# A change to a kernel

A Trainium2 kernel in raw Bass. Each change is traced through the code before it is run; then its result is given, and at the end why.

## The inputs

The reference program's inputs, by name, type and shape:

~~~text
x: float32 [16, 128, 160, 160]
L0_conv_proj_w: float32 [64, 128]
L0_conv_dw1_w3: float32 [64, 1, 3, 3]
L0_conv_dw1_b3: float32 [64]
L0_conv_dw1_w5: float32 [64, 1, 5, 5]
L0_conv_dw1_b5: float32 [64]
L0_conv_dw2_w7: float32 [64, 1, 7, 7]
L0_conv_dw2_b7: float32 [64]
L0_conv_dw2_w9: float32 [64, 1, 9, 9]
L0_conv_dw2_b9: float32 [64]
L0_conv_dw2_w11: float32 [64, 1, 11, 11]
L0_conv_dw2_b11: float32 [64]
L0_conv_att1_w: float32 [2, 64]
L0_conv_att1_b: float32 [2]
L0_conv_att2_w: float32 [3, 64]
L0_conv_att2_b: float32 [3]
L0_conv_sp_w: float32 [2, 2, 7, 7]
L0_conv_sp_b: float32 [2]
~~~

## The kernel

This version passes the check below. Parts that the changes do not touch are left out, as marked.

~~~python
from contextlib import ExitStack
import concourse.bass as bass
from concourse import mybir
ALU = mybir.AluOpType
ACT = mybir.ActivationFunctionType
AX = mybir.AxisListType
F32 = mybir.dt.float32
I32 = mybir.dt.int32
H = W = 160
PIX = H * W
C, C2 = 128, 64
K1 = (3, 5)
K2 = (7, 9, 11)
Q1 = 4
RIN1, ROUT1 = 32, 28
NB1 = 6
T1 = W // Q1
TO1 = T1 + 1
N1 = NB1 * TO1
J1 = 11
WB1 = 8 * RIN1
G = 4
NG = C2 // G
# ... lines 24 to 29 left out
RR, CC = 6, 10
PB = RR * CC
BR, BK = 9, 6
NPHS = (5, 4)
SL = 270
SLO = 243
TY, TJ = 23, 20
WS2 = 360
SHIFTS = ((0, 0), (-1, 0), (1, 0), (0, 1), (-1, 1), (1, 1))
NT = 27
NU2 = 5
ROWS2 = 18
# ... lines 42 to 52 stand in the diff
    with ctx:
        def sb(name, shape, dt=F32):
            return ctx.enter_context(nc.sbuf_tensor(name, shape, dt))
        def sem(name):
            return ctx.enter_context(nc.semaphore(name))
        def dram(name, shape, dt=F32):
            return nc.dram_tensor(name, shape, dt).ap()
        pad1_d = dram("pad1_d", (2 * C2 * J1, 64))
        padsp_d = dram("padsp_d", (28, 128))
# ... lines 62 to 68 stand in the diff
        strip_d = dram("strip_d", (3, BK, 54, 30 * C2))
        map1_d = dram("map1_d", (B, 2, 168, W))
        map2_d = dram("map2_d", (B, 2, 168, W))
        gate_d = dram("gate_d", (B, 168, W))
        X = sb("X", [128, NB1, TO1, C2])
        L = sb("L", [128, SL * C2])
        RX = sb("RX", [128, 15680])
        RA, RE, RO, RS = RX[:, 0:5120], RX[:, 5120:10240], RX[:, 10240:15360], RX[:, 15360:15680]
        xsb = [t.rearrange("p (i w) -> p i w", w=W) for t in (RE, RO)]
        w2t = [RA[:, 720 * j:720 * j + 720].rearrange("p (c z) -> p c z", c=2) for j in range(4)]
        binf = [RA[:, 2880 + 1080 * q:2880 + 1080 * q + 1080] for q in range(2)]
        xc = [RA[:, 512 * q:512 * q + 512] for q in range(XCR)]
# ... lines 81 to 91 stand in the diff
        Lc = L[:, :].rearrange("p (n c) -> p n c", c=C2)
# ... lines 93 to 101 stand in the diff
        wn1 = sb("wn1", [C2, 34])
        projt = sb("projt", [C, C2])
        a1t = sb("a1t", [C2, 2])
# ... lines 105 to 109 left out
        bias1 = sb("bias1", [128, C2])
# ... lines 111 to 119 left out
        tab2 = L[0:C2, 0:3 * TJ * TY * CC].rearrange("p (v j y u) -> p v j y u", v=3, j=TJ, y=TY)
        pad2 = L[0:C2, 13800:13800 + 3 * TY * 29].rearrange("p (v y z) -> p v y z", v=3, y=TY)
        pad1 = L[0:C2, 15801:15801 + 2 * J1 * 64].rearrange("p (v j z) -> p v j z", v=2, j=J1)
        padsp = RA[0:1, 0:28 * 128].rearrange("p (r z) -> p r z", z=128)
        btile = RA[0:C2, 3584:3584 + 3 * WS2].rearrange("p (v z) -> p v z", v=3)
        spw = RA[0:1, 4664:4664 + 196]
        wnat = RS[0:C2, 0:285]
        psA = [ctx.enter_context(nc.psum_tensor(f"psA{i}", [128, 512], F32)) for i in range(2)]
        psB = [ctx.enter_context(nc.psum_tensor(f"psB{i}", [128, 512], F32)) for i in range(2)]
        psC = [ctx.enter_context(nc.psum_tensor(f"psC{i}", [128, 512], F32)) for i in range(4)]
        waits_met = sem("waits_met")
        s_wnat = sem("s_wnat")
# ... lines 132 to 141 stand in the diff
        psum_set = sem("psum_set")
        ident_zero = sem("ident_zero")
# ... lines 144 to 156 left out
        idx_moved = sem("idx_moved")
# ... lines 158 to 164 stand in the diff
        nat1_ready = sem("nat1_ready")
        map1_stored = sem("map1_stored")
        att1_stored = sem("att1_stored")
# ... lines 168 to 182 left out
        sig_done = sem("sig_done")
        gate_sum = sem("gate_sum")
        gate_stored = sem("gate_stored")
        g1_loaded = sem("g1_loaded")
# ... lines 187 to 192 left out
        f2_add = sem("f2_add")
# ... lines 194 to 196 left out
        xa_loaded = [sem(f"xa_loaded{i}") for i in range(3)]
        pr_ready = sem("pr_ready")
        f1_mm = sem("f1_mm")
        f1_add = sem("f1_add")
# ... lines 201 to 206 stand in the diff
                return
            eng.wait_ge(s, value)
        def wait_alone(eng, s, value):
            if isinstance(value, int) and value <= 0:
                return
            eng.wait_ge(s, value)
            eng.sem_inc(waits_met)
        def repeat(eng, lo, hi, body, written=0):
            for i in range(lo, min(lo + written, hi)):
                body(i)
            if lo + written < hi:
                with eng.Fori(lo + written, hi) as i:
                    body(i)
        class Turn:
            def __init__(self, s):
                fixed = isinstance(s, int)
# ... lines 223 to 229 stand in the diff
        def samples(eng, body):
            for s in range(4):
# ... lines 232 to 238 stand in the diff
        def view(ap, offset, dims):
# ... lines 240 to 245 stand in the diff
            return X2[u % 2] * m + (32 * (u // 2 + 1) if u < 4 else 80)
# ... lines 247 to 250 left out
        def _(sp):
            with nc.allow_non_contiguous_dma(reason="small weights, once"):
# ... lines 253 to 264 left out
                for v in range(2):
                    sp.dma_start(b1n[:, v:v + 1], bass.AP(b1[v].tensor, 0, [[1, C2], [1, 1]])).then_inc(s_wnat, 16)
                for v in range(3):
                    sp.dma_start(b2n[:, v:v + 1], bass.AP(b2[v].tensor, 0, [[1, C2], [1, 1]])).then_inc(s_wnat, 16)
                sp.dma_start(attb[:, 0:2], bass.AP(att1_b.tensor, 0, [[2, 1], [1, 2]])).then_inc(s_wnat, 16)
                sp.dma_start(attb[:, 2:5], bass.AP(att2_b.tensor, 0, [[3, 1], [1, 3]])).then_inc(s_wnat, 16)
# ... lines 271 to 290 stand in the diff
                        src = bass.AP(tab2_d.tensor, (v * C2 * TJ + CC * dc) * TY * CC + (5 - rr) * CC,
                                      [[TY * CC, CC], [TJ * TY * CC, C2], [1, 180]])
                        sp.dma_start(w2_d[v, CC * rr:CC * rr + CC, :, 180 * dc:180 * dc + 180], src).then_inc(s_tables, 16)
            def store_map2(m):
                for mm in range(2):
# ... lines 296 to 302 stand in the diff
                                         bass.AP(map1_d.tensor, m * (2 * 168 * W) + k * 168 * W, [[W, 48], [SPB * W, 4], [1, W]])
                                         ).then_inc(min_loaded, 16)
                    for cg in range(2):
                        for k in range(3):
                            n = 10 if (cg, k) == (1, 2) else 30
                            dst = bass.AP(map2_d.tensor, m * (2 * 168 * W) + (mm * 168 + 3) * W + 90 * cg + 30 * k,
                                          [[18 * W, BR], [W, 18], [1, n]])
                            src = Mt[k:NT:3, mm, 540 * cg:540 * cg + 540].rearrange("p (r j) -> p r j", j=30)[:, :, 0:n]
# ... lines 311 to 346 left out
            def store_att1(s):
                wait_alone(sp, conv1_evac, 32 * (s + 1))
                for b in range(NB1):
                    n = min(ROUT1, H - ROUT1 * b)
                    for k in range(Q1):
                        t0, j = (1 if k < 2 else 0), (k + 2) % 4
                        dst = bass.AP(nat_d.tensor, s * (PIX * C2) + (ROUT1 * b * W + j) * C2, [[W * C2, n], [Q1 * C2, T1], [1, C2]])
                        sp.dma_start(dst, X[32 * k:32 * k + n, b, t0:t0 + T1, :]).then_inc(att1_stored, 16)
# ... lines 355 to 361 stand in the diff
                        d0 = p * BK * 54 * 1920 + p0 * 1920
                        f0 = s * (PIX * C2) + (p + 3 * p0) * W * C2
                        for do, fo, strips, run in ((54 * 1920, 15 * C2, 4, 1920), (15 * C2, 0, 1, 960), (5 * 54 * 1920, 135 * C2, 1, 1600)):
                            mid = [[54 * 1920, strips]] if strips > 1 else []
                            mid2 = [[1920, strips]] if strips > 1 else []
                            sp.dma_start(bass.AP(strip_d.tensor, d0 + do, [[1920, n]] + mid + [[1, run]]),
                                         bass.AP(nat_d.tensor, f0 + fo, [[3 * W * C2, n]] + mid2 + [[1, run]])).then_inc(strip_stored, 16)
            def load_g1(m):
                wait_alone(sp, pr_ready, 16 * m)
                sp.dma_start(G1[:, :, :, :].rearrange("p u r j -> p (u r) j"),
                             bass.AP(gate_d.tensor, m * (168 * W), [[10, PX1], [800, 32], [1, 10]])).then_inc(g1_loaded, 16)
            def turn(t):
                s, m = t.s, t.m
                if t.two:
                    store_map2(m)
                    load_maps(m)
                    load_gate(m)
# ... lines 379 to 384 stand in the diff
                        store_xf(m, u)
                        if t.conv2:
# ... lines 387 to 392 left out
                elif t.conv2:
                    sp.wait_ge(s_ones, 1)
                    wait_alone(sp, strip_stored, SST * s)
                    for bc in range(BK):
# ... lines 397 to 435 stand in the diff
                    wait_alone(pool, conv1_mm, 32 * s)
                    wait_alone(pool, out2_stored[0], X2[0] * (s - 2))
                elif b == 1:
                    wait_alone(pool, out2_stored[1], X2[1] * (s - 2))
                    for q in range(3):
                        wait_alone(pool, out1_stored[q], 32 * XA[q] * (s - 3))
# ... lines 442 to 447 left out
            def zero_rows(s, b):
                jb = s * NB1 + b
                if b == 0:
                    wait_alone(pool, conv1_mm, 32 * s)
# ... lines 452 to 455 left out
                rows = slice(0, 2) if b == 0 else slice(H - (ROUT1 * b - 2), RIN1)
                nc.gpsimd.memset(xsb[b % 2][:, rows, :], 0.0).then_inc(x_zeroed, 1)
# ... lines 458 to 473 stand in the diff
            def store_map1(s):
                wait_alone(pool, nat1_ready, s + 1)
                for m in range(2):
                    v = nat1[64 + 32 * m:64 + 32 * m + 28, :].rearrange("p (b w) -> p b w", w=W)
                    d = map1_d[s, m, 3:3 + 140, :].rearrange("(b i) w -> i b w", i=ROUT1)
# ... lines 479 to 526 stand in the diff
                    wait_alone(pool, w2_doubled, 32 * k + 4)
                if t.next:
# ... lines 529 to 539 stand in the diff
            samples(pool, turn)
# ... lines 541 to 557 stand in the diff
                nc.scalar.activation(xc[f % XCR], psA[f % 2][:, :], ACT.Identity).then_inc(xc_ready, 1)
            def evac_proj(s, f, n):
                b, k = divmod(f, NF)
                act.wait_ge(turn_mm, n + 1)
                dst = X[:, b, 0:T1, :].rearrange("p (v t) c -> p t v c", v=2)[:, 4 * k:4 * k + 4, :, :]
                nc.scalar.activation(dst, psB[f % 2][:, :].rearrange("p (t v c) -> p t v c", t=4, v=2),
                                     ACT.Identity).then_inc(proj_evac, 1)
# ... lines 565 to 571 stand in the diff
                for f in range(1, NFS):
# ... lines 573 to 589 stand in the diff
                for hf in range(2):
# ... lines 591 to 594 left out
                    ins.then_inc(sig_done, 1)
# ... lines 596 to 610 left out
            def turn(t):
# ... lines 612 to 614 left out
                if t.two:
                    sigmoids(m)
                if t.new:
# ... lines 618 to 640 stand in the diff
                        last = 2 if t.new else 1
# ... lines 642 to 662 left out
        def _(pe):
# ... lines 664 to 709 left out
            def route(t):
# ... lines 711 to 719 left out
                for n, (o, m, rhs) in enumerate(((32, 2, a1t), (40, 3, a2t), (48, 3, a2t))):
                    ins = nc.tensor.matmul(psA[0][0:1, o:o + m], pooled[:, n:n + 1], rhs[:, :], start=True, stop=True)
# ... lines 722 to 740 stand in the diff
                wait_alone(pe, min_steps, 3 * (m + 1))
                for kw in range(7):
                    ins = nc.tensor.matmul(psB[hf][0:104, 0:320], wsp[0:112, kw, 0:104], minc[0:112, 2 * hf:2 * hf + 2, kw:kw + W],
                                           start=(kw == 0), stop=(kw == 6))
                ins.then_inc(sp_mm, 1)
            def turn_gate(m):
                wait_alone(pe, sig_done, 2 * (m + 1))
# ... lines 748 to 764 left out
            def finish1(n, u):
                pe.wait_ge(pr_ready, 16 * n + u + 1)
                for hb in range(2):
# ... lines 768 to 774 stand in the diff
                wait_alone(pe, bin_ready, 16 * k + g + 1)
                src = binf[q].rearrange("p (c f k b) -> p c f k b", c=G, f=5, k=BK)
                for p in range(2):
                    wait_alone(pe, w2_doubled, 32 * k + 4 * h + 2 * q + p + 1)
                    wait_alone(pe, conv2_evac, k * 32 + 2 * g + p - 1)
                    for ch in range(2):
                        for n, (dr, dc) in enumerate(SHIFTS):
                            a, b = max(0, -dr), min(BR, BR - dr)
                            z = 180 * dc + 60 * (1 - dr)
                            for r in range(2):
                                nf = NPHS[r]
                                for cg in range(2):
                                    kk = 3 - (dc if cg == 1 else 0)
                                    o = psC[2 * p + r][64 * cg:64 * cg + PB, ch * nf * 27:(ch + 1) * nf * 27].rearrange(
                                        "p (f k b) -> p f k b", f=nf, k=3)
                                    rows = slice(64 * r, 64 * r + PB + 1)
                                    ins = nc.tensor.matmul(o[:, :, 0:kk, a:b], w2t[2 * q + p][rows, ch, z:z + PB],
                                                           src[rows, 2 * p + ch, 0:nf, 3 * cg + dc:3 * cg + dc + kk, a + dr:b + dr],
                                                           start=(n == 0), stop=(n == 5), skip_group_check=True)
                    ins.then_inc(conv2_mm, 1)
            def turn(t):
# ... lines 796 to 801 left out
                else:
# ... lines 803 to 816 stand in the diff
                                if halves == 0 and pieces > 0:
                                    wait_alone(pe, g2_ready, m + 1)
                                if pieces == 0:
                                    wait_alone(pe, sig_done, 2 * (m + 1))
# ... lines 821 to 830 left out
                if t.conv2:
                    if isinstance(s, int) and s == 1:
                        pe.wait_ge(psum_set, 1)
                    wait_alone(pe, map2_evac, 6 * (s - 1))
# ... lines 835 to 841 stand in the diff
            for t in psC:
                ins = nc.vector.memset(t[:, :], 1.0)
            ins.then_inc(psum_set, 1)
            dve.wait_ge(s_memset, 1)
# ... lines 846 to 952 left out
            def spread1(s):
                dve.wait_ge(red1_steps, s + 1)
                wait_alone(dve, map1_stored, 64 * s)
                for m in range(2):
                    a = M1[:, m, :].rearrange("p (b t) -> p b t", t=TO1)
                    d = nat1[64 + 32 * m:64 + 32 * m + ROUT1, :].rearrange("p (b t k) -> p b t k", b=NB1, k=Q1)
                    for k in range(Q1):
# ... lines 960 to 973 stand in the diff
            def spread2(m):
# ... lines 975 to 1018 left out
            def finish2(m, u):
# ... lines 1020 to 1022 left out
                for t9 in range(9):
# ... lines 1024 to 1039 left out
                    ins.then_inc(f2_add, 1)
            def gate1(n, u):
                q = u % 2
# ... lines 1043 to 1049 stand in the diff
                dve.wait_ge(xa_loaded[u % 3], xa_count(n, u))
# ... lines 1051 to 1057 stand in the diff
                if t.two:
                    spread2(m)
# ... lines 1060 to 1064 left out
                if t.new:
                    take_x(s, NB1 - 1)
                    stats_total(s)
                    route_means(s)
# ... lines 1069 to 1080 stand in the diff
                                gate1(n, u + 2)
                        if what != "f1" and t.two:
                            if what == "gt":
# ... lines 1084 to 1089 stand in the diff
                                if u < NU2 - 2:
                                    gate2(m, u + 2)
                if t.new:
                    reduce1(s)
# ... lines 1094 to 1104 stand in the diff
            samples(dve, turn)
# ... lines 1106 to 1127 left out
~~~

## The check

Each version is built for the chip and then run in the instruction-level simulator with its race detector on. The run must end, and the outputs must be finite and agree with the reference within bounds. A version can fail by a data race, a semaphore race, a deadlock, NaN or inf, wrong values, a read of memory that it has not written, or a refusal by the build. The simulator fills memory that was never written with NaN and refuses most reads of bytes that still belong to an earlier tile.

## Change 1, to the kernel above

~~~diff
--- before.py
+++ after.py
@@ -42,11 +42,16 @@
 NU1 = 16
 PX1 = 80
 SPB = 40
+W1B = 5
 MEAN_STEPS, ROUTE_STEPS = 17, 30
 AFTER = {0: (("f1", 0),), 1: (("gt", 0), ("f1", 1)), 2: (("f2", 0), ("f1", 2)), 3: (("f2", 1), ("f1", 3)),
          4: (("f2", 2), ("f1", 4)), 5: (("f2", 3), ("f1", 5)), 6: (("f2", 4), ("f1", 6)),
          7: (("f1", 7),), 8: (("f1", 8),), 9: (("f1", 9),), 10: (("f1", 10),),
          11: (("f1", 11),), 12: (("f1", 12), ("f1", 13)), 13: (("f1", 14),), 14: (("f1", 15),), 15: ()}
+AFTER_LAST = {0: (("gt", 0), ("f1", 0), ("f2", 0)), 1: (("f1", 1), ("f1", 2), ("f2", 1)), 2: (("f1", 3), ("f1", 4), ("f2", 2)),
+              3: (("f1", 5), ("f1", 6), ("f2", 3)), 4: (("f1", 7), ("f1", 8), ("f2", 4))}
+AFTER_LAST.update({g: (("f1", g + 4),) for g in range(5, 12)})
+AFTER_LAST.update({g: () for g in range(12, 16)})
 def conv_block(nc, x, proj_w, w1, b1, w2, b2, att1_w, att1_b, att2_w, att2_b, sp_w, sp_b, out):
     B = x.shape[0]
     ctx = ExitStack()
@@ -62,7 +67,6 @@
         band1_d = dram("band1_d", (RIN1, 2, C2, J1 * 32))
         bandsp_d = dram("bandsp_d", (48, 28, 64))
         tab2_d = dram("tab2_d", (3, C2, TJ, TY * CC))
-        w1_d = dram("w1_d", (2, 128, C2, WB1))
         w2_d = dram("w2_d", (3, 64, C2, WS2))
         bias_d = dram("bias_d", (2, C2))
         nat_d = dram("nat_d", (B, H, W, C2))
@@ -81,11 +85,14 @@
         Mt = RA[0:NT, 1536:3696].rearrange("p (m z) -> p m z", m=2)
         nat1 = RA[:, 1536:2496]
         m1 = RA[:, 3696:4336].rearrange("p (b w) -> p b w", b=4)
-        at = [RA[0:PX1, 1280 * q:1280 * q + 1280].rearrange("p (r j c) -> p r j c", r=2, j=10) for q in range(2)]
-        pr = [RA[0:PX1, 2560 + 1280 * q:2560 + 1280 * q + 1280] for q in range(2)]
+        Xf = X[:, :, :, :].rearrange("p b t c -> p (b t c)")
+        at = [[t[0:PX1, 1280 * q:1280 * q + 1280].rearrange("p (r j c) -> p r j c", r=2, j=10) for q in range(2)] for t in (RA, Xf)]
+        pr = [[t[0:PX1, 2560 + 1280 * q:2560 + 1280 * q + 1280] for q in range(2)] for t in (RA, Xf)]
         xf = [RE[:, 0:ROWS2 * W], RO[:, 0:ROWS2 * W]]
-        w1t = [RE[:, 2880 + 1024 * q:2880 + 1024 * q + 1024].rearrange("p (c z) -> p c z", c=G) for q in range(2)]
-        xa = [RX[:, 13120 + 800 * q:13120 + 800 * q + 800] for q in range(3)]
+        MM = sb("MM", [128, 1464])
+        w1t = [t.rearrange("p (c z) -> p c z", c=2) for t in [RE[:, 2880 + 704 * j:2880 + 704 * j + 704] for j in range(3)]
+               + [MM[:, 704 * j:704 * j + 704] for j in range(2)]]
+        xa = [[t[:, 800 * q:800 * q + 800] for q in range(3)] for t in (RX[:, 13120:15520], Xf[:, 5120:7520])]
         sg = RO[64:64 + SPB, 0:1280].rearrange("p (o n) -> p o n", o=2)
         Gt = RO[0:NT, 0:1080]
         Gp = RO[0:NT, 1080:2232].rearrange("p (f z) -> p f z", f=9)
@@ -93,9 +100,9 @@
         ident = sb("ident", [128, 128])
         wsp = sb("wsp", [128, 7, 128])
         minc = sb("minc", [128, 4, W + 6])
-        M1 = sb("M1", [128, 2, N1])
-        M2 = sb("M2", [128, 2, SLO])
-        M2a = sb("M2a", [128, 2, SLO])
+        M1 = MM[:, 0:492].rearrange("p (m z) -> p m z", m=2)
+        M2 = MM[:, 492:978].rearrange("p (m z) -> p m z", m=2)
+        M2a = MM[:, 978:1464].rearrange("p (m z) -> p m z", m=2)
         mask = sb("mask", [32, 18])
         G1 = sb("G1", [PX1, NU1, 2, 10])
         G2s = sb("G2s", [128, SL])
@@ -132,10 +139,12 @@
         s_memset = sem("s_memset")
         s_zeroed = sem("s_zeroed")
         s_pad = sem("s_pad")
-        s_pad_d = sem("s_pad_d")
+        pad1_stored = sem("pad1_stored")
+        pads_stored = sem("pads_stored")
+        tab2_stored = sem("tab2_stored")
+        s_band1 = sem("s_band1")
         s_band = sem("s_band")
         s_tables = sem("s_tables")
-        s_w1 = sem("s_w1")
         s_wsp = sem("s_wsp")
         s_ones = sem("s_ones")
         pad2_done = sem("pad2_done")
@@ -158,7 +167,9 @@
         idx_ready = sem("idx_ready")
         idx_taken = sem("idx_taken")
         bias_loaded = sem("bias_loaded")
-        w1_loaded = [sem(f"w1_loaded{i}") for i in range(2)]
+        w1_loaded = [sem(f"w1_loaded{i}") for i in range(W1B)]
+        w1_steps = sem("w1_steps")
+        w1_ready = sem("w1_ready")
         conv1_mm = sem("conv1_mm")
         conv1_evac = sem("conv1_evac")
         red1_steps = sem("red1_steps")
@@ -201,6 +212,7 @@
         out1_stored = [sem(f"out1_stored{i}") for i in range(3)]
         X2 = (32 + 32 + 16, 32 + 32)
         XA = (6, 5, 5)
+        NZ = 10
         ST1, SST, LND, MP2 = 16 * 24, 16 * 18, 16 * 24, 16 * 12
         def wait(eng, s, value):
             if isinstance(value, int) and value <= 0:
@@ -223,7 +235,11 @@
                 self.s, self.m, self.n, self.k = s, s - 2, s - 3, s - 1
                 self.new = not fixed or s < B
                 self.two = not fixed or 2 <= s <= B + 1
-                self.one = not fixed or 3 <= s <= B + 2
+                self.one = not fixed or 3 <= s <= B + 1
+                if fixed and s == B + 1:
+                    self.n = B - 1
+                self.also = fixed and s == B
+                self.after = AFTER_LAST if fixed and s == B + 1 else AFTER
                 self.conv2 = not fixed or 1 <= s <= B
                 self.next = not fixed or s + 1 < B
                 self.first = 1 if fixed and s <= 1 else 0
@@ -232,7 +248,7 @@
                 body(Turn(s))
             with eng.Fori(4, B - 1) as s:
                 body(Turn(s))
-            for s in range(B - 1, B + 3):
+            for s in range(B - 1, B + 2):
                 body(Turn(s))
         def neg_step(ap, count):
             return bass.AP(ap.tensor, ap.offset, [list(ap.ap[0]), [-1, count]])
@@ -240,6 +256,10 @@
             return bass.AP(ap.tensor, ap.offset + offset, [list(ap.ap[0])] + [list(d) for d in dims])
         def wait_x(eng, s, b):
             eng.wait_ge(x_loaded[b % 2], 16 * (3 * s + b // 2 + 1))
+        def w1_count(s, pair):
+            return 16 * ((7 if pair % W1B < 2 else 6) * s + pair // W1B + 1)
+        def late(n):
+            return 1 if isinstance(n, int) and n >= B - 3 else 0
         def xa_count(n, u):
             return 32 * (XA[u % 3] * n + u // 3 + 1)
         def xf_count(m, u):
@@ -271,20 +291,19 @@
                 sp.dma_start(spbt[:, :], bass.AP(sp_b.tensor, 0, [[0, 128], [1, 2]])).then_inc(s_wnat, 16)
                 for v in range(2):
                     sp.dma_start(bias_d[v:v + 1, :], bass.AP(b1[v].tensor, 0, [[C2, 1], [1, C2]])).then_inc(s_wnat, 16)
-            def expand(band, pad, rows, n, width):
+            def expand(band, pad, rows, n, width, done):
                 sp.dma_start(bass.AP(band.tensor, 0, [[width, n], [n * width, rows], [1, width]]),
-                             bass.AP(pad.tensor, width - 1, [[2 * width, n], [-1, rows], [1, width]])).then_inc(s_band, 16)
-            sp.wait_ge(s_pad_d, 16 * 7)
-            expand(band1_d, pad1_d, RIN1, 2 * C2 * J1, 32)
-            expand(bandsp_d, padsp_d, 48, 28, 64)
-            sp.wait_ge(s_band, 32)
-            for v in range(2):
-                for k in range(Q1):
-                    sp.dma_start(w1_d[v, 32 * k:32 * k + 32, :, :], band1_d[:, v, :, (3 - k) * 32:(3 - k) * 32 + WB1]).then_inc(s_w1, 16)
-            sp.wait_ge(s_memset, 1)
+                             bass.AP(pad.tensor, width - 1, [[2 * width, n], [-1, rows], [1, width]])).then_inc(done, 16)
+            sp.wait_ge(pad1_stored, 16)
+            expand(band1_d, pad1_d, RIN1, 2 * C2 * J1, 32, s_band1)
+            sp.wait_ge(pads_stored, 16 * 5)
+            expand(bandsp_d, padsp_d, 48, 28, 64, s_band)
+            sp.wait_ge(s_band, 16)
+            sp.wait_ge(s_memset, 2)
             for i in range(2):
                 sp.dma_start(wsp[64 * i:64 * i + 48, :, :].rearrange("p k (o z) -> p (k o) z", o=2),
                              bandsp_d[:, 14 * i:14 * i + 14, :]).then_inc(s_wsp, 16)
+            sp.wait_ge(tab2_stored, 16)
             for v in range(3):
                 for rr in range(RR):
                     for dc in range(2):
@@ -296,7 +315,7 @@
                     wait_alone(sp, map2_evac, 6 * m + 3 * mm + 3)
                     if mm == 0:
                         if isinstance(m, int) and m == 0:
-                            sp.wait_ge(s_zeroed, 16 * 6)
+                            sp.wait_ge(s_zeroed, 16 * NZ)
                         wait_alone(sp, map1_stored, 64 * (m + 1))
                         for k in range(2):
                             sp.dma_start(m1[64 * k:64 * k + 48, :, :],
@@ -355,7 +374,7 @@
             def make_strips(s):
                 wait_alone(sp, landed, LND * s)
                 if isinstance(s, int) and s == 0:
-                    sp.wait_ge(s_zeroed, 16 * 6)
+                    sp.wait_ge(s_zeroed, 16 * NZ)
                 wait_alone(sp, att1_stored, ST1 * (s + 1))
                 for p in range(3):
                     for p0, n in row_groups(p):
@@ -379,6 +398,8 @@
                     load_xf(m, 0)
                     wait_alone(sp, g2_mm, m + 1)
                     load_xf(m, 1)
+                    if not t.new and not t.conv2:
+                        load_g1(m)
                     if t.conv2:
                         wait_alone(sp, strip_stored, SST * s)
                     for u in range(NU2):
@@ -397,39 +418,34 @@
                         land(s - 1, bc)
                 if t.new:
                     store_att1(s)
-                if t.two:
+                if t.two and (t.new or t.conv2):
                     load_g1(m)
                 if t.new:
                     make_strips(s)
             samples(sp, turn)
             for q in range(2):
                 sp.wait_ge(out2_stored[q], X2[q] * B)
-            sp.wait_ge(s_w1, 16 * 8)
             sp.wait_ge(s_tables, 16 * 36)
             sp.wait_ge(g1_loaded, 16 * B)
         @block.gpsimd
         def _(pool):
-            nc.gpsimd.memset(X[:, :, :, :].rearrange("p b t c -> p (b t c)"), 0.0)
-            nc.gpsimd.memset(L[:, :], 1.0).then_inc(ident_zero, 1)
-            pool.wait_ge(ident_zero, 1)
             nc.gpsimd.memset(L[0:C2, 13800:17280], 0.0)
-            nc.gpsimd.memset(RA[0:C2, 0:4664], 0.0)
+            nc.gpsimd.memset(RA[0:C2, 0:4664], 0.0).then_inc(s_memset, 1)
+            nc.gpsimd.memset(minc[:, :, :], 0.0)
             nc.gpsimd.memset(RE[:, 0:2 * W], 0.0).then_inc(x_zeroed, 1)
             nc.gpsimd.memset(ident[:, :], 0.0).then_inc(ident_zero, 1)
             nc.gpsimd.memset(wsp[:, :, :], 0.0)
-            nc.gpsimd.memset(minc[:, :, :], 0.0)
             nc.gpsimd.memset(mask[:, :], 1.0)
             nc.gpsimd.memset(G2s[:, :], 1.0).then_inc(s_memset, 1)
-            pool.wait_ge(ident_zero, 2)
+            pool.wait_ge(ident_zero, 1)
             nc.gpsimd.affine_select(ident[:, :], ident[:, :], [[-1, 128]], ALU.not_equal, 1.0, base=0,
                                     channel_multiplier=1).then_inc(ident_ready, 1)
-            pool.wait_ge(s_memset, 1)
+            pool.wait_ge(s_memset, 2)
             nc.gpsimd.affine_select(mask[:, 16:18], mask[:, 16:18], [[0, 2]], ALU.is_ge, 0.0, base=23,
                                     channel_multiplier=-1).then_inc(s_memset, 1)
-            pool.wait_ge(s_memset, 2)
+            pool.wait_ge(s_memset, 3)
             pool.wait_ge(ident_ready, 1)
             pool.wait_ge(x_zeroed, 1)
-            Xf = X[:, :, :, :].rearrange("p b t c -> p (b t c)")
             def load_x(s, b):
                 jb = s * NB1 + b
                 if b == 0:
@@ -458,16 +474,22 @@
                 wait_alone(pool, x_zeroed, 2 * s + (1 if b == 0 else 2))
             load_x(0, 0)
             load_x(0, 1)
-            pool.dma_start(strip_d.rearrange("a b c d -> (a b c d)").rearrange("(p n) -> p n", p=128), Xf[:, 0:14580]).then_inc(s_zeroed, 16)
+            def zero(dst, parts, times, n):
+                pool.dma_start(dst, view(minc[0:parts, :, :], 0, [[0, times], [1, n]])).then_inc(s_zeroed, 16)
+            sd = strip_d.tensor
+            for half in range(2):
+                zero(bass.AP(sd, 480 * half, [[1920, 54], [BK * 54 * 1920, 3], [1, 480]]), 54, 3, 480)
+            zero(bass.AP(sd, 5 * 54 * 1920 + 1600, [[1920, 54], [BK * 54 * 1920, 3], [1, 320]]), 54, 3, 320)
+            for p in range(1, 3):
+                zero(bass.AP(sd, (p * BK * 54 + 53) * 1920, [[54 * 1920, BK], [480, 4], [1, 480]]), BK, 4, 480)
             for md in (map1_d, map2_d):
-                mv = md.rearrange("b m h w -> (b m) (h w)")
-                pool.dma_start(mv[:, 0:3 * W], Xf[0:2 * B, 0:3 * W]).then_inc(s_zeroed, 16)
-                pool.dma_start(mv[:, 163 * W:168 * W], Xf[0:2 * B, 0:5 * W]).then_inc(s_zeroed, 16)
-            gv = gate_d.rearrange("b h w -> b (h w)")
-            pool.dma_start(gv[:, 160 * W:168 * W], Xf[0:B, 0:8 * W]).then_inc(s_zeroed, 16)
-            pool.wait_ge(s_pad_d, 16 * 7)
-            nc.gpsimd.memset(L[0:C2, 0:17280], 1.0).then_inc(s_ones, 1)
-            pool.wait_ge(s_ones, 1)
+                zero(bass.AP(md.tensor, 0, [[168 * W, 2 * B], [240, 2], [1, 240]]), 2 * B, 2, 240)
+                zero(bass.AP(md.tensor, 163 * W, [[168 * W, 2 * B], [400, 2], [1, 400]]), 2 * B, 2, 400)
+            zero(bass.AP(gate_d.tensor, 160 * W, [[168 * W, B], [640, 2], [1, 640]]), B, 2, 640)
+            def set_ones():
+                pool.wait_ge(tab2_stored, 16)
+                nc.gpsimd.memset(L[:, :], 1.0).then_inc(s_ones, 1)
+                pool.wait_ge(s_ones, 1)
             def double_w2(k, h, j):
                 wait_alone(pool, w2_loaded[j], 16 * (k * 8 + h + 1))
                 nc.gpsimd.tensor_copy(w2t[j][64:128, :, :], w2t[j][0:64, :, :]).then_inc(w2_doubled, 1)
@@ -479,48 +501,56 @@
                     pool.dma_start(d, v[:, 0:5, :]).then_inc(map1_stored, 16)
                     pool.dma_start(map1_d[s, m, 143:163, :], v[0:20, 5, :]).then_inc(map1_stored, 16)
             def load_at(n, u):
-                pool.dma_start(at[u % 2].rearrange("p r j c -> p r (j c)"),
+                pool.dma_start(at[late(n)][u % 2].rearrange("p r j c -> p r (j c)"),
                                bass.AP(nat_d.tensor, n * (PIX * C2) + u * (10 * W * C2), [[10 * C2, PX1], [5 * W * C2, 2], [1, 640]])
                                ).then_inc(at_loaded[u % 2], 16)
             def load_xa(n, u):
                 for k in range(2):
                     src = bass.AP(x.tensor, n * (C * PIX) + u * (10 * W) + 5 * W * k, [[PIX, C2], [1, 800]])
-                    pool.dma_start(xa[u % 3][64 * k:64 * k + 64, :], src).then_inc(xa_loaded[u % 3], 16)
+                    pool.dma_start(xa[late(n)][u % 3][64 * k:64 * k + 64, :], src).then_inc(xa_loaded[u % 3], 16)
             def store_xa(n, u):
                 wait_alone(pool, f1_add, 32 * n + 2 * u + 2)
                 for k in range(2):
                     dst = bass.AP(out.tensor, n * (C * PIX) + u * (10 * W) + 5 * W * k, [[PIX, C2], [1, 800]])
-                    pool.dma_start(dst, xa[u % 3][64 * k:64 * k + 64, :]).then_inc(out1_stored[u % 3], 16)
-            def finish1(t):
-                s, m, n = t.s, t.m, t.n
+                    pool.dma_start(dst, xa[late(n)][u % 3][64 * k:64 * k + 64, :]).then_inc(out1_stored[u % 3], 16)
+            def begin1(t, n):
+                s, m = t.s, t.m
                 wait_alone(pool, f1_mm, 32 * n)
-                wait_alone(pool, map1_stored, 64 * min(s, B) if isinstance(s, int) else 64 * s)
-                if t.new:
+                if late(n):
+                    pool.wait_ge(att1_stored, ST1 * B)
+                    pool.wait_ge(red1_steps, B)
+                else:
+                    wait_alone(pool, map1_stored, 64 * s)
                     wait_alone(pool, turn_mm, NFS * (s + 1))
                     wait_alone(pool, x_summed, NB1 * (s + 1))
-                if t.two:
                     wait_alone(pool, min_steps, 3 * (m + 1))
                 for u in range(2):
                     load_at(n, u)
                 for u in range(2):
                     wait_alone(pool, out1_stored[u], 32 * XA[u] * n)
                     load_xa(n, u)
-                for u in range(NU1):
-                    if u < NU1 - 2:
-                        wait_alone(pool, pr_ready, 16 * n + u + 1)
-                        load_at(n, u + 2)
-                        wait_alone(pool, out1_stored[(u + 2) % 3], xa_count(n, u + 2) - 32)
-                        load_xa(n, u + 2)
-                    store_xa(n, u)
+            def piece1(n, u):
+                if u < NU1 - 2:
+                    wait_alone(pool, pr_ready, 16 * n + u + 1)
+                    load_at(n, u + 2)
+                    wait_alone(pool, out1_stored[(u + 2) % 3], xa_count(n, u + 2) - 32)
+                    load_xa(n, u + 2)
+                store_xa(n, u)
             def turn(t):
-                s, k = t.s, t.k
+                s, n, k = t.s, t.n, t.k
                 if t.new:
                     for b in range(2, NB1):
                         if b == NB1 - 1:
                             zero_rows(s, b)
                         load_x(s, b)
+                if isinstance(s, int) and s == 0:
+                    set_ones()
                 if t.one:
-                    finish1(t)
+                    begin1(t, n)
+                    for u in range(NU1):
+                        piece1(n, u)
+                if t.also:
+                    begin1(t, n + 1)
                 if t.conv2:
                     for j in range(4):
                         double_w2(k, 0, j)
@@ -529,11 +559,18 @@
                     zero_rows(s + 1, 0)
                     load_x(s + 1, 0)
                     load_x(s + 1, 1)
-                if t.conv2:
+                if t.also:
+                    for g in range(NG):
+                        piece1(n + 1, g)
+                        if g < NG - 2:
+                            for p in range(2):
+                                double_w2(k, (g + 2) // 2, 2 * (g % 2) + p)
+                elif t.conv2:
                     def pairs(h):
                         for j in range(4):
                             double_w2(k, h, j)
                     repeat(pool, 1, 8, pairs)
+                if t.conv2:
                     wait_alone(pool, w2_doubled, 32 * (k + 1))
                 if t.new:
                     store_map1(s)
@@ -541,17 +578,18 @@
             for q in range(3):
                 pool.wait_ge(out1_stored[q], 32 * XA[q] * B)
             pool.wait_ge(map1_stored, 64 * B)
-            pool.wait_ge(s_zeroed, 16 * 6)
+            pool.wait_ge(s_zeroed, 16 * NZ)
         @block.scalar
         def _(act):
+            act.wait_ge(s_pad, 1)
+            act.dma_start(pad1_d.rearrange("(v c j) z -> c v (j z)", v=2, c=C2),
+                          pad1.rearrange("p v j z -> p v (j z)")).then_inc(pad1_stored, 16)
+            act.wait_ge(s_pad, 3)
+            act.dma_start(padsp_d.rearrange("(a r) z -> a r z", a=1), padsp).then_inc(pads_stored, 16)
+            for r in range(PB, 64):
+                act.dma_start(w2_d[:, r, :, :].rearrange("v c z -> c v z"), btile).then_inc(pads_stored, 16)
             act.wait_ge(s_pad, 4)
-            act.dma_start(pad1_d.rearrange("(v c j) z -> c v (j z)", v=2, c=C2),
-                          pad1.rearrange("p v j z -> p v (j z)")).then_inc(s_pad_d, 16)
-            act.dma_start(padsp_d.rearrange("(a r) z -> a r z", a=1), padsp).then_inc(s_pad_d, 16)
-            act.dma_start(tab2_d.rearrange("v c j z -> c v (j z)"), tab2.rearrange("p v j y u -> p v (j y u)")).then_inc(s_pad_d, 16)
-            for r in range(PB, 64):
-                act.dma_start(w2_d[:, r, :, :].rearrange("v c z -> c v z"), btile).then_inc(s_pad_d, 16)
-            act.wait_ge(s_pad_d, 16 * 7)
+            act.dma_start(tab2_d.rearrange("v c j z -> c v (j z)"), tab2.rearrange("p v j y u -> p v (j y u)")).then_inc(tab2_stored, 16)
             def drain(s, f, n):
                 act.wait_ge(proj_mm, n + 1)
                 wait(act, turn_mm, n - XCR + 1)
@@ -565,7 +603,7 @@
             def project(s):
                 n0 = NFS * s
                 if isinstance(s, int) and s == 0:
-                    act.wait_ge(s_zeroed, 16 * 6)
+                    act.wait_ge(pads_stored, 16 * 5)
                 drain(s, 0, n0)
                 wait_alone(act, red1_steps, s)
                 wait_alone(act, att1_stored, ST1 * s)
@@ -573,17 +611,23 @@
                     drain(s, f, n0 + f)
                     evac_proj(s, f - 1, n0 + f - 1)
                 evac_proj(s, NFS - 1, n0 + NFS - 1)
-            def load_w1(g, v1):
-                act.dma_start(w1t[g % 2].rearrange("p c z -> p (c z)"),
-                              w1_d[v1, :, G * g:G * g + G, :].rearrange("p c z -> p (c z)")).then_inc(w1_loaded[g % 2], 16)
-            def evac_conv1(s, g):
-                for p in range(2):
-                    wait_alone(act, conv1_mm, s * 32 + 2 * g + p + 1)
-                    for ch in range(2):
-                        c = G * g + 2 * p + ch
-                        ins = nc.scalar.activation(X[:, :, :, c:c + 1].rearrange("p b t c -> p (b t c)"),
-                                                   psA[p][:, ch * N1:(ch + 1) * N1], ACT.Identity, bias=bias1[:, c:c + 1])
-                    ins.then_inc(conv1_evac, 1)
+            def load_w1(pair, v1):
+                act.dma_start(w1t[pair % W1B][0:32, :, :].rearrange("p c z -> p (c z)"),
+                              band1_d[:, v1, 2 * pair:2 * pair + 2, :].rearrange("p c z -> p (c z)")).then_inc(w1_loaded[pair % W1B], 16)
+            def widen_w1(s, pair):
+                t = w1t[pair % W1B]
+                wait_alone(act, w1_loaded[pair % W1B], w1_count(s, pair))
+                nc.scalar.activation(t[32:64, :, 32:352], t[0:32, :, 0:320], ACT.Identity).then_inc(w1_steps, 1)
+            def double_w1(s, pair):
+                t = w1t[pair % W1B]
+                wait_alone(act, w1_steps, 32 * s + pair + 1)
+                nc.scalar.activation(t[64:128, :, 96:352], t[0:64, :, 32:288], ACT.Identity).then_inc(w1_ready, 1)
+            def evac_conv1(s, pair):
+                for ch in range(2):
+                    c = 2 * pair + ch
+                    ins = nc.scalar.activation(X[:, :, :, c:c + 1].rearrange("p b t c -> p (b t c)"),
+                                               psA[pair % 2][:, ch * N1:(ch + 1) * N1], ACT.Identity, bias=bias1[:, c:c + 1])
+                ins.then_inc(conv1_evac, 1)
             def sigmoids(m):
                 wait_alone(act, out2_stored[1], X2[1] * m)
                 wait_alone(act, x_summed, NB1 * min(m + 3, B) if isinstance(m, int) else NB1 * (m + 3))
@@ -618,23 +662,33 @@
                     wait_alone(act, conv1_evac, 32 * s)
                     wait_alone(act, idx_ready, s + 1)
                     if isinstance(s, int) and s == 0:
-                        act.wait_ge(s_w1, 16 * 8)
+                        act.wait_ge(s_band1, 16)
                     v1 = act.value_load(idx[0:1, 0:1], min_val=0, max_val=1)
                     act.sem_inc(idx_taken)
+                    for pair in range(W1B):
+                        load_w1(pair, v1)
                     act.dma_start(bias1[:, :], bass.AP(bias_d.tensor, v1 * C2, [[0, 128], [1, C2]])).then_inc(bias_loaded, 16)
-                    for g in range(2):
-                        load_w1(g, v1)
+                    widen_w1(s, 0)
+                    widen_w1(s, 1)
+                    double_w1(s, 0)
+                    double_w1(s, 1)
                     wait_alone(act, bias_loaded, 16 * (s + 1))
                 for g in range(NG):
                     if t.new:
-                        evac_conv1(s, g)
-                        if g < NG - 2:
-                            load_w1(g + 2, v1)
+                        for pair in (2 * g, 2 * g + 1):
+                            wait_alone(act, conv1_mm, s * 32 + pair + 1)
+                            if pair + W1B < 32:
+                                load_w1(pair + W1B, v1)
+                            if pair + 2 < 32:
+                                widen_w1(s, pair + 2)
+                            evac_conv1(s, pair)
+                            if pair + 2 < 32:
+                                double_w1(s, pair + 2)
                     if g == NG - 2 and t.conv2:
                         wait_alone(act, map1_stored, 64 * s)
                         if t.two:
                             wait_alone(act, min_steps, 3 * (m + 1))
-                        if t.one:
+                        if t.one and not t.also:
                             wait_alone(act, f1_mm, 32 * (n + 1))
                         if isinstance(s, int) and s == 1:
                             act.wait_ge(s_tables, 16 * 36)
@@ -722,19 +776,18 @@
                 ins.then_inc(logits_mm, 1)
                 if t.two:
                     spatial(t.m, 1)
-            def conv1(s, g):
-                pe.wait_ge(w1_loaded[g % 2], 16 * (s * 8 + g // 2 + 1))
-                for p in range(2):
-                    wait(pe, conv1_evac, s * 32 + 2 * g + p - 1)
-                    for ch in range(2):
-                        cc = 2 * p + ch
-                        c = G * g + cc
-                        o = psA[p][:, ch * N1:(ch + 1) * N1].rearrange("p (b t) -> p b t", t=TO1)
-                        rhs = X[:, :, 0:T1, c:c + 1].rearrange("p b t c -> p b (t c)")
-                        nc.tensor.matmul(o[:, :, 0:T1], w1t[g % 2][:, cc, 0:128], rhs, start=True, stop=False, skip_group_check=True)
-                        ins = nc.tensor.matmul(o[:, :, 1:1 + T1], w1t[g % 2][:, cc, 128:256], rhs, start=False, stop=True,
-                                               skip_group_check=True)
-                    ins.then_inc(conv1_mm, 1)
+            def conv1(s, pair):
+                wait_alone(pe, w1_ready, 32 * s + pair + 1)
+                wait_alone(pe, conv1_evac, s * 32 + pair - 1)
+                w = w1t[pair % W1B]
+                for ch in range(2):
+                    c = 2 * pair + ch
+                    o = psA[pair % 2][:, ch * N1:(ch + 1) * N1].rearrange("p (b t) -> p b t", t=TO1)
+                    rhs = X[:, :, 0:T1, c:c + 1].rearrange("p b t c -> p b (t c)")
+                    nc.tensor.matmul(o[:, :, 0:T1], w[:, ch, 96:224], rhs, start=True, stop=False, skip_group_check=True)
+                    ins = nc.tensor.matmul(o[:, :, 1:1 + T1], w[:, ch, 224:352], rhs, start=False, stop=True,
+                                           skip_group_check=True)
+                ins.then_inc(conv1_mm, 1)
             def spatial(m, hf):
                 if isinstance(m, int) and m == 0:
                     pe.wait_ge(s_wsp, 32)
@@ -768,7 +821,7 @@
                     wait(pe, f1_add, 2 * (16 * n + u) + hb - 1)
                     for jj in range(5):
                         j = 5 * hb + jj
-                        ins = nc.tensor.transpose(psB[hb][:, PX1 * jj:PX1 * jj + PX1], pr[u % 2][:, 128 * j:128 * j + 128],
+                        ins = nc.tensor.transpose(psB[hb][:, PX1 * jj:PX1 * jj + PX1], pr[late(n)][u % 2][:, 128 * j:128 * j + 128],
                                                   ident[0:PX1, 0:PX1])
                     ins.then_inc(f1_mm, 1)
             def conv2(k, g, q, h):
@@ -803,14 +856,16 @@
                     wait_alone(pe, f2_add, 45 * m)
                     wait_alone(pe, f1_add, 32 * n)
                     if t.two:
+                        wait_alone(pe, sig_done, 2 * m)
                         turn_map2(m)
                         for hf in range(2):
                             spatial(m, hf)
                 pieces, halves = 0, 0
                 for g in range(NG):
                     if t.new:
-                        conv1(s, g)
-                    for what, u in AFTER[g]:
+                        for pair in (2 * g, 2 * g + 1):
+                            conv1(s, pair)
+                    for what, u in t.after[g]:
                         if what == "f1" and t.one:
                             if t.two:
                                 wait_alone(pe, f2_add, 45 * m + 9 * halves)
@@ -835,7 +890,13 @@
                     def groups(h):
                         for q in range(2):
                             conv2(k, 2 * h + q, q, h)
-                    repeat(pe, 0, 8, groups, t.first)
+                    if t.also:
+                        wait_alone(pe, f2_add, 45 * (m + 1))
+                        for g in range(NG):
+                            conv2(k, g, g % 2, g // 2)
+                            finish1(n + 1, g)
+                    else:
+                        repeat(pe, 0, 8, groups, t.first)
             samples(pe, turn)
         @block.vector
         def _(dve):
@@ -960,14 +1021,16 @@
                         t0 = 1 if k < 2 else 0
                         ins = nc.vector.tensor_copy(d[:, :, :, (k + 2) % 4], a[32 * k:32 * k + ROUT1, :, t0:t0 + T1])
                 ins.then_inc(nat1_ready, 1)
-            def reduce2(k):
-                for part2, lo, hi, dst in ((24, 0, 48, M2a), (32, 48, 64, M2)):
+            def reduce2(k, parts=((24, 0, 48, M2a), (32, 48, 64, M2))):
+                for part2, lo, hi, dst in parts:
                     dve.wait_ge(conv2_evac, 32 * k + part2)
                     src = Lc[0:124, :, lo:hi].rearrange("p (u f k t) c -> p f u k t c", u=NU2, k=3, t=2)
                     for mm, op in ((0, ALU.add), (1, ALU.max)):
                         for par in range(2):
                             nc.vector.tensor_reduce(dst[0:124, mm, :].rearrange("p (f b k) -> p f b k", f=9, k=3)[:, :, par:BR:2, :],
                                                     src[:, :, 0:NU2 - par, :, par, :], AX.X, op).then_inc(red2_parts, 1)
+                if parts[-1][0] < 32:
+                    return
                 dve.wait_ge(red2_parts, 8 * (k + 1))
                 for mm, op in ((0, ALU.add), (1, ALU.max)):
                     nc.vector.tensor_tensor(M2[0:124, mm, :], M2[0:124, mm, :], M2a[0:124, mm, :], op).then_inc(red2_steps, 1)
@@ -1043,7 +1106,7 @@
                 dve.wait_ge(at_loaded[q], 16 * (8 * n + u // 2 + 1))
                 wait(dve, f1_mm, 2 * (16 * n + u) - 2)
                 g = G1[:, u:u + 1, :, :].rearrange("p u r j -> p (u j) r").unsqueeze(3).broadcast_to([PX1, 10, 2, C2])
-                nc.vector.tensor_tensor(pr[q].rearrange("p (j r c) -> p j r c", j=10, r=2), at[q].rearrange("p r j c -> p j r c"), g,
+                nc.vector.tensor_tensor(pr[late(n)][q].rearrange("p (j r c) -> p j r c", j=10, r=2), at[late(n)][q].rearrange("p r j c -> p j r c"), g,
                                         ALU.mult).then_inc(pr_ready, 1)
             def finish1(n, u):
                 q = u % 2
@@ -1051,7 +1114,7 @@
                 for hb in range(2):
                     dve.wait_ge(f1_mm, 2 * (16 * n + u) + hb + 1)
                     src = psB[hb][:, 0:5 * PX1].rearrange("p (j r g) -> p r g j", j=5, r=5)
-                    d = xa[u % 3].rearrange("p (r g j) -> p r g j", r=5, j=10)[:, :, :, 5 * hb:5 * hb + 5]
+                    d = xa[late(n)][u % 3].rearrange("p (r g j) -> p r g j", r=5, j=10)[:, :, :, 5 * hb:5 * hb + 5]
                     nc.vector.tensor_tensor(d, src, d, ALU.add).then_inc(f1_add, 1)
             def turn(t):
                 s, m, n, k = t.s, t.m, t.n, t.k
@@ -1069,12 +1132,12 @@
                     route_indices(s)
                 if t.two:
                     sum_gate(m)
-                if t.one:
+                if t.one and (t.new or t.conv2):
                     wait_alone(dve, g1_loaded, 16 * (n + 1))
                     for u in range(2):
                         gate1(n, u)
                 for g in range(NG):
-                    for what, u in AFTER[g]:
+                    for what, u in t.after[g]:
                         if what == "f1" and t.one:
                             finish1(n, u)
                             if u < NU1 - 2:
@@ -1084,6 +1147,10 @@
                                 spread_gate(m)
                                 take_gate(m)
                                 gate2(m, 0)
+                                if not t.new and not t.conv2:
+                                    wait_alone(dve, g1_loaded, 16 * (n + 1))
+                                    for v in range(2):
+                                        gate1(n, v)
                                 gate2(m, 1)
                             else:
                                 finish2(m, u)
@@ -1094,11 +1161,22 @@
                 if t.next:
                     take_x(s + 1, 0)
                     take_x(s + 1, 1)
-                if t.conv2:
+                if t.also:
+                    wait_alone(dve, g1_loaded, 16 * (n + 2))
+                    for u in range(2):
+                        gate1(n + 1, u)
+                    for u in range(NU1):
+                        finish1(n + 1, u)
+                        if u < NU1 - 2:
+                            gate1(n + 1, u + 2)
+                        if u == 13:
+                            reduce2(k, ((24, 0, 48, M2a),))
+                    reduce2(k, ((32, 48, 64, M2),))
+                elif t.conv2:
                     reduce2(k)
                 if t.new:
                     if isinstance(s, int) and s == 0:
-                        dve.wait_ge(s_pad_d, 16 * 7)
+                        dve.wait_ge(s_zeroed, 16 * NZ)
                     spread1(s)
             for b in range(2):
                 take_x(0, b)
~~~

### Trace

1. Hunks in order.
- Constants: adds `W1B`, `AFTER_LAST`.
- DRAM: `w1_d` goes.
- Buffers: `at`, `pr`, `xa` gain a second set in `Xf`. `MM` holds `M1`, `M2`, `M2a` and two of five `w1t` slots.
- Semaphores: `s_pad_d` splits into `pad1_stored`, `pads_stored`, `tab2_stored`; `s_band1`, `w1_steps`, `w1_ready` are new.
- `Turn`: the last turn goes, `also` and `after` appear.
- SP: the waits before `expand` are split, and `load_g1` is placed earlier in the last turn.
- Pool: the `X` memset goes, zeroing reads `minc`, `set_ones` follows the loads of turn 0, and `finish1` splits into `begin1`/`piece1`.
- ACT: pad stores are issued one by one, and `w1` is widened on chip.
- PE and DVE: conv1 goes by pair, with interleaving at `s == B`.

2. Is the on-chip `w1` expansion right? The load fills partitions 0..31, columns 0..351 (J1*32 = 352). `t[32:64, :, 32:352]` takes a shift of 32, and `t[64:128, :, 96:352]` takes `t[0:64, :, 32:288]`, a shift of 64. Partition 32k+r at column 96+z therefore holds band column 96+z-32k, which is the old `(3 - k) * 32 + z`. PE reads only 96..351, all written. The formula holds.

3. Slot reuse. Pair 0 uses slot 0; pair 5 is loaded after `conv1_mm` of pair 0 (`conv1_mm, s * 32 + pair + 1`). Pairs 0, 5, ..., 30 make 7 loads for slots 0 and 1, and 6 for the others, as `w1_count` has it. `widen_w1` of pair+2 overwrites the slot of pair-3, whose matmuls precede the pair's. For pair 31 no load or widen is issued. Each double waits for its own widen through `w1_steps`. Closed.

4. `MM` space is 492+486+486 = 1464 elements, no growth. Slots 3 and 4 cover 0..1407, over `M1`, `M2` and `M2a`. ACT loads them after `idx_ready, s + 1`, which DVE raises after `spread1(s-1)` in its own order. The body of `reduce1` is left out, so the exact wait before it writes `M1` cannot be seen.

5. Removed `X` memset: does conv1 read column 40 unwritten? `rhs` is `X[:, :, 0:T1, ...]`, columns 0..39, all written by `evac_proj`. In PSUM the second matmul adds on columns 1..39 and overwrites column 40, since the first matmul's start cleared the bank's bits (PSUM page of the Trainium skill). Two groups share the bank, but channel 1 starts only after channel 0 has finished. No stale read.

6. Late turns. `late(n)` holds for n = B-3, B-2, B-1, that is turns B, B and B+1. `begin1` waits `att1_stored, ST1 * B` and `red1_steps, B`, so `X` is free. In turn B, `load_g1(B-2)` waits `pr_ready` 16*(B-2), met by gates of n = B-3. PE does conv2(g) then `finish1(n + 1, g)`; Pool doubles group g+2 after piece g, and conv2(g+2) needs that. At g = 0 the four doubles of h = 0 cover groups 0 and 1. At g = 13 the last pair is doubled. No cycle in the printed lines. In turn B+1, `gate1(n, 0)` follows `take_gate` on DVE, so `finish1` on PE, waiting `pr_ready`, cannot overwrite the gate's PSUM early.

7. Zeroing through `minc`: the count is 2+1+2+4+1 = 10 = `NZ`; the largest run, 640, fits 664. `minc` was memset before the `x_zeroed` memset, which Pool waits for. DVE waits `s_zeroed` in turn 0 before minc is used later. The source is sound.

8. Do the destinations overlap? The half-strip DMAs name `[[1920, 54], [BK * 54 * 1920, 3], [1, 480]]`: strip 0, rows 0..53, for every p. The p = 1, 2 DMAs start at `(p * BK * 54 + 53) * 1920`, covering row 53 of all six strips in full. Row 53 of strip 0 at p = 1, columns 0..959, is thus named by both; so is row 53 of strip 5, columns 1600..1919. There is no wait between these issues; the 10 increments are waited for only as a whole. The DMA page of the Trainium skill states that two DMAs, even on one queue, are not ordered in their writes. Both write zeros, so values survive, but the writes are unordered.

9. Who protects `L` when `set_ones` runs? It has `pool.wait_ge(tab2_stored, 16)` and then `memset(L[:, :], 1.0)`. The ACT DMA that reads `pad1`, `L[0:64, 15801:17209]`, increments `pad1_stored`, another semaphore. The old code waited for `s_pad_d, 16 * 7`, which counted that store; the new wait counts only the tab2 store.

10. Could another path order them? `pad1_stored` is waited for only by SP. SP then issues `expand(band1_d, ...)`, whose `s_band1` ACT waits for at the `idx` load of turn 0. Pool reaches `set_ones` after `load_x(0, 5)`, whose needs are projection and stats of early blocks; `project(0)` waits `pads_stored, 16 * 5`, which leaves pad1 out. The new name cannot stand in unchanged hidden lines. `tab2_stored` comes from a later DMA on the ACT queue, but by the same rule its completion says nothing of pad1's read being complete on all engines: a DMA is spread over several engines that finish independently. So the pad1 read and the memset of those bytes have no order, in any schedule.

11. Remaining: `s_memset` counts moved by one, SP raised its wait to 2; a DVE wait for the mask, if any, is in left-out lines. `s_pad` thresholds 1, 3 and 4 depend on left-out DVE lines too.

12. Weighing: deadlock and value faults were not found in the printed lines. Two conflicts lack an order: the overlapping zero DMAs on row 53 of `strip_d`, issued first, and the `pad1` store against `set_ones`. Both are expected to be reported as a data race. The doubt left is whether the detector takes DMAs of one queue as ordered, which would spare both.

Verdict before the run: it fails with a data race (chance of passing: 27 in 100).

### Result

The version failed with a data race.

~~~text
RaceCondition: Single-core race (core 0)
WRITE(strip_d) without proper synchronization with prior op WRITE(strip_d) that updates s_zeroed to 16, but this WRITE only waited on s_zeroed >= 0. Both are SDMA packets (numbered per (queue, engine) ring, over the whole run, in the order their producers registered them): prior is packets on SWDGE queue 0 (qPoolDynamic) engines 0,1,2,3,4,5,6,7,8 (#2 on engine 0); current is packets on SWDGE queue 0 (qPoolDynamic) engines 0,11,12,13,14,15 (#5 on engine 0): the two DMAs spray these bytes over their engines differently (or the simulator does not know which engine moves which byte of one of them, [cut]
Prior Instruction I-1351 :  PL DMACopy out=[dt.float32@strip_d_set:[[1920, 54], [622080, 3], [1, 480]]] in=[dt.float32@minc_set:[[664, 54], [0, 3], [1, 480]]] queue=qPoolDynamic mode=Copy oob_is_err=True cce_op=AluOpType.bypass single_packet=False ant_dge_precooked=False  update:S[s_zeroed]+=16
Current Instruction I-1354 :  PL DMACopy out=[dt.float32@strip_d_set+723840:[[103680, 6], [480, 4], [1, 480]]] in=[dt.float32@minc_set:[[664, 6], [0, 4], [1, 480]]] queue=qPoolDynamic mode=Copy oob_is_err=True cce_op=AluOpType.bypass single_packet=False ant_dge_precooked=False  update:S[s_zeroed]+=16
~~~

## Trying a fix

Step 8 found this: I-1351 is the `half` 0 store, I-1354 the `p` = 1 row-53 store (offset 723840), unordered on strip 0. The engine text is cut. The row stores need all three earlier increments, 48. Steps 9 and 10's `pad1` race needs `pad1_stored` in `set_ones`.

~~~diff
--- before.py
+++ after.py
@@ -481,4 +481,5 @@
                 zero(bass.AP(sd, 480 * half, [[1920, 54], [BK * 54 * 1920, 3], [1, 480]]), 54, 3, 480)
             zero(bass.AP(sd, 5 * 54 * 1920 + 1600, [[1920, 54], [BK * 54 * 1920, 3], [1, 320]]), 54, 3, 320)
+            pool.wait_ge(s_zeroed, 16 * 3)
             for p in range(1, 3):
                 zero(bass.AP(sd, (p * BK * 54 + 53) * 1920, [[54 * 1920, BK], [480, 4], [1, 480]]), BK, 4, 480)
@@ -488,4 +489,5 @@
             zero(bass.AP(gate_d.tensor, 160 * W, [[168 * W, B], [640, 2], [1, 640]]), B, 2, 640)
             def set_ones():
+                pool.wait_ge(pad1_stored, 16)
                 pool.wait_ge(tab2_stored, 16)
                 nc.gpsimd.memset(L[:, :], 1.0).then_inc(s_ones, 1)
~~~

Three stores bring `s_zeroed` to exactly 48 before either row-53 store is issued, so both overlaps are ordered and `NZ` stays 10. `set_ones` now waits for both stores that read `L`. Neither wait depends on later Pool work, and no space is added. The remaining risk is a second fault behind the first: `M1` sharing bytes with two `w1t` slots, or the late turns, where left-out lines decide. Chance of passing: 66 in 100.

The patched version passed the check.

The run confirms that the fault named in the message is gone; the patched version was not run on a chip. The wait at 48 orders the row stores, so it cures the reported race, and Pool now halts there until the first three stores have landed. Both sides write zeros, so the bytes in `strip_d` end the same with or without that wait. "Steps 9 and 10's `pad1` race needs `pad1_stored`" is false: `tab2_stored` at 16 already covers that read, so the wait is redundant. "`M1` sharing bytes with two `w1t` slots" is false too: `M1` is elements 0 to 491 of `MM`, all within slot 3 (0 to 703); it is `M2`, 492 to 977, that meets both slots.

## Why change 1 failed

The rule comes from the message and the Trainium skill's DMA page: two DMAs on one queue are not ordered in their writes, and nothing orders the engines against each other. Before the change one DMA cleared all of `strip_d`, naming each element once.

A chip would not be harmed: both DMAs copy zeros from `minc`, the last bytes are zero in either order, and consumers wait for all increments (not run on a chip).

The trace in hindsight. Step 8 decided it: the overlap that it names contains the reported pair, which shares columns 0..479 of row 53 in strip 0 at `p` = 1, and its columns 0..959 and 1600..1919 recount correctly. Step 10 is false: "its completion says nothing of pad1's read being complete on all engines". Both ACT stores have 64 as outer dim, so each uses k = 16, on all 16 engines. Within one queue of one engine a later packet's write comes after an earlier packet's read, so `tab2_stored` at 16 covers the `pad1` read. Step 12's "Two conflicts lack an order" and "Both are expected to be reported as a data race" are therefore false too: only the `strip_d` overlap lacks an order. The patched version waits for `pad1_stored` as well, so its pass says nothing on this point. The message settles the closing doubt for this pair: one queue did not order two DMAs whose bytes are sprayed differently. Within one ring, too, a write after an earlier write is not ordered. Steps 4 and 11 rested on left-out lines.

To carry over. When one writing DMA is split into several, work out each pattern's first and last row and column, and check that no two DMAs without a wait between them write the same element. The check reports such a pair even where both write zero.
